# A change to a kernel

A Trainium2 kernel in raw Bass. Each change is traced through the code before it is run; then its result is given, and at the end why.

## The inputs

From the reference program:

~~~python
kernel_name = 'mk_perceiver_d1_seqx_r8_b7f3fa'
~~~

The reference program's inputs, by name, type and shape:

~~~text
x: float32 [16, 64, 128]
ctx_1024: float32 [16, 1601, 128]
L0_xattn_Wq: float32 [128, 128]
L0_xattn_bq: float32 [128]
L0_xattn_Wk: float32 [128, 128]
L0_xattn_bk: float32 [128]
L0_xattn_Wv: float32 [128, 128]
L0_xattn_bv: float32 [128]
L0_xattn_Wo: float32 [128, 128]
L0_xattn_bo: float32 [128]
L0_attn_ln1_w: float32 [128]
L0_attn_ln1_b: float32 [128]
L0_attn_ln2_w: float32 [128]
L0_attn_ln2_b: float32 [128]
L0_attn_in_proj_w: float32 [644, 128]
L0_attn_conv_w: float32 [384, 4]
L0_attn_conv_b: float32 [384]
L0_attn_dt_bias: float32 [4]
L0_attn_A_log: float32 [4]
L0_attn_D_param: float32 [4]
L0_attn_norm_w: float32 [256]
L0_attn_out_proj_w: float32 [128, 256]
L0_attn_fc_w: float32 [512, 128]
L0_attn_fc_b: float32 [512]
L0_attn_proj_w: float32 [128, 512]
L0_attn_proj_b: float32 [128]
L0_ffn_centroid: float32 [8, 128]
L0_ffn_Wg: float32 [8, 128, 342]
L0_ffn_bg: float32 [8, 342]
L0_ffn_W1: float32 [8, 128, 342]
L0_ffn_b1: float32 [8, 342]
L0_ffn_W2: float32 [8, 342, 128]
L0_ffn_b2: float32 [8, 128]
~~~

## The kernel

This version passes the check below. Parts that the changes do not touch are left out, as marked.

~~~python
from contextlib import ExitStack
import concourse.bass as bass
from concourse import mybir
ALU = mybir.AluOpType
ACT = mybir.ActivationFunctionType
AX = mybir.AxisListType
F32 = mybir.dt.float32
BF16 = mybir.dt.bfloat16
P = 128
B, LQ, LK = 16, 64, 1601
H, HD = 16, 8
T = B * LQ
NT = T // P
EPS = 1e-5
G = 4
GH = H // G
PAIR = 2 * HD
TERM = 3 * PAIR
HALVES = (0, 64)
NK = (LK + P - 1) // P
CH = 401
LKP = NK * P
LKS = 1632
VW, VH = GH * HD + 2, GH - 1
# ... lines 25 to 34 stand in the diff
V_BK, V_BQ, V_LN1W, V_LN1B, V_LN2W, V_LN2B = 0, 1, 5, 6, 7, 8
V_CW, V_CB, V_D, V_NW, V_FCB = 9, 21, 24, 26, 28
V_BQL = 32
NV = 36
R_BV, R_BO, R_PB, R_ALOG, R_DTB = 0, 128, 256, 384, 388
NR = 392
MH = 4
E, NH, HT = 8, 3, 114
DT_LAST = 15
def keys_of(k):
    return min(P, LK - k * P)
def units_at(i, k):
    found = []
    for b in (i + 1, i + 2):
        lead = {1: 0, 2: 3}.get(b)
        found += [(b, u) for u in range(16) if 1 <= b < B and NK * i + k == (
            NK * (b - 2) + UNIT_STEPS[u] if lead is None else NK * (b - 1) - lead + (lead + 8) * u // 16)]
    return found
def sums_at(i, k):
    return [(b, s) for b in (i - 1, i) if b >= 0 for s in range(NK) if NK * (b - i) + SUM_STEPS[s] == k]
def keys_at(i, k):
# ... lines 56 to 62 stand in the diff
    found += [("s", p, at - 5 * p) for p in range(3) if at in (5 * p, 5 * p + 1)]
    return found + [("o", p, 0) for p in range(3) if at == 5 * p + 4]
TOKENS = (0, P, 512, T)
SPARE_FIRST = [("v", 0, j) for j in range(4)] + [("k", 1, c) for c in range(4)] + [("x", 1, 0), ("x", 2, 0)]
SPARE_FIRST += [("q", 1, 0), ("q", 1, 1)]
SPARE_LATER = [("q", 1, 2), ("q", 1, 3)] + [("v", 1, 0), ("v", 1, 1), ("q", 2, 0), ("q", 2, 1), ("v", 1, 2),
               ("v", 1, 3), ("q", 2, 2), ("q", 2, 3)] + [("k", 2, c) for c in range(4)]
SPARE = {what: n for n, what in enumerate(SPARE_FIRST + SPARE_LATER)}
QUERIES_OF = {2: ("q", 1, G - 1), 8: ("q", 2, G - 1)}
LATE_Q = [what for what in SPARE_FIRST + SPARE_LATER if what[0] == "q"]
def ring_order():
    order = [("k", 0, 0), ("k", 0, 1), ("x", 0, 0), ("q", 0, 0)]
    order += [("m", 0, u) for u in range(16)] + [("t", 0, 0), ("v", 2, 0), ("v", 2, 1)]
    for i in range(B):
        for k in range(NK):
            order += [("k",) + half for half in keys_at(i, k) if half[1] == 0]
            order += [("m",) + unit for unit in units_at(i, k)[:1]]
            if k == V_STEP and 0 < i < B - 2:
                order += [("v", i + 2, half) for half in range(2)]
            order += [("k",) + half for half in keys_at(i, k) if half[1] == 1]
            order += [("m",) + unit for unit in units_at(i, k)[1:]]
            if k == turn_step(i) and i + 1 < B:
                order += [("t", i + 1, 0)]
            order += [what for what in tail_at(i, k) if what[0] != "w" and what[2] == 0]
    return order
# ... lines 88 to 94 stand in the diff
EMPTIED = {what: emptied(what) for what in ring_order()}
HOLDERS = ring_order()
def spend(pe, out, lhs, rhs, times):
    for _ in range(times):
        pe.matmul(out, lhs, rhs, start=True, stop=True)
def attention(nc, A, keep):
    with ExitStack() as ctx:
        def sb(name, shape, dt=F32):
            return ctx.enter_context(nc.sbuf_tensor(name, shape, dt))
        def pb(name, shape, dt=F32):
            return ctx.enter_context(nc.psum_tensor(name, shape, dt))
        def sem(name):
            return ctx.enter_context(nc.semaphore(name))
        wq = sb("wq", [P, G, P])
        wkv = sb("wkv", [P, 2, P])
        wkv_hi = sb("wkv_hi", [P, 2, P], BF16)
        wkv_lo = sb("wkv_lo", [P, 2, P], BF16)
        one = sb("one", [P, 1])
        nident = sb("nident", [P, P])
        bq_exp = sb("bq_exp", [P, G])
        stats = sb("stats", [P, NT, 6])
        mean_var = sb("mean_var", [P, NT, 2])
        rstd = sb("rstd", [P, NT])
        shift_x = sb("shift_x", [P, NT])
        xn = sb("xn", [P, NT, P])
        xnT = sb("xnT", [P, T])
        root_of_one = sb("root_of_one", [P, 1])
        q_terms = sb("q_terms", [P, G, T], BF16)
        ctx_in = sb("ctx_in", [P, 2, LK])
        ctx_hi = sb("ctx_hi", [P, 2, LKP], BF16)
        ctx_lo = sb("ctx_lo", [P, 2, LKP], BF16)
        k_full = sb("k_full", [P, 4 * CH])
        k_hi = sb("k_hi", [P, LKS], BF16)
        k_lo = sb("k_lo", [P, LKS], BF16)
        k_stack = sb("k_stack", [P, NSLOT, G, LKS], BF16)
        q_cur = sb("q_cur", [P, NQ, G, 2, LQ], BF16)
        values = sb("values", [P, NSLOT, NK, G * VW])
        probs = sb("probs", [P, NPROB, H * LQ])
        half_max = sb("half_max", [P, 2, 2, G, 4])
        row_max = sb("row_max", [P, 16])
        ones_in = sb("ones_in", [2 * NSLOT * G, LKS], BF16)
        shift_hi = sb("shift_hi", [16, P], BF16)
        shift = sb("shift", [16, P], BF16)
        o_tok, oT = xn[:, 0:4, :], xn[:, 4:8, :]
        sel_in = xnT[0:3 * MH, 0:MH * P]
        o_rden = sb("o_rden", [P, 2, H])
        wide = pb("wide", [P, 2, 1024])
        score = pb("score", [P, NSCORE, 512])
        sums = pb("sums", [P, 512])
        q_full = keep.sums
        s_x = sem("s_x")
        s_const = sem("s_const")
        s_wkv = sem("s_wkv")
        s_later = sem("s_later")
        s_ctx = [sem(f"s_ctx{i}") for i in range(2)]
        s_ones = sem("s_ones")
        s_one = sem("s_one")
        s_wsplit = sem("s_wsplit")
        s_init = sem("s_init")
        s_stat = sem("s_stat")
        s_sqrt = sem("s_sqrt")
        s_xn = sem("s_xn")
        s_norm = sem("s_norm")
        s_head = sem("s_head")
        s_low0 = sem("s_low0")
        s_klo0 = sem("s_klo0")
        s_ident = sem("s_ident")
        s_wq = sem("s_wq")
        s_nident = sem("s_nident")
        s_qhigh0 = sem("s_qhigh0")
        s_qlow = sem("s_qlow")
        s_spare = sem("s_spare")
        s_spare_out = sem("s_spare_out")
        s_first = sem("s_first")
        s_splithi = sem("s_splithi")
        s_split = sem("s_split")
        s_wide = sem("s_wide")
        s_by_act = sem("s_by_act")
        s_by_dve = sem("s_by_dve")
        s_khi0 = sem("s_khi0")
        s_khi = sem("s_khi")
        s_klo = sem("s_klo")
        s_stack = [[sem(f"s_stack{i}_{pair}") for pair in range(2)] for i in range(NSLOT)]
# ... lines 178 to 184 left out
        s_pv = sem("s_pv")
# ... lines 186 to 197 left out
        def is_empty(e, what):
            act_did, count = EMPTIED[what]
            e.wait_ge(s_by_act if act_did else s_by_dve, count)
# ... lines 201 to 205 left out
        def filled(e, what):
            e.wait_ge(s_wide, RING[what] + 1)
            return RING[what] % 2
# ... lines 209 to 215 left out
        def stack_lies(e, b, pair):
            e.wait_ge(s_stack[b % NSLOT][pair], N_STACK * (b // NSLOT + 1))
        @block.sync
        def _(sp):
# ... lines 220 to 232 left out
            def at_step(i, k):
                if i >= 1:
                    sp.wait_ge(s_score, 2 * (NK * i + k))
# ... lines 236 to 257 left out
            def stack(i, b):
                n = b % NSLOT
                if b >= NSLOT:
                    sp.wait_ge(s_score, 2 * NK * (b - NSLOT + 1))
# ... lines 262 to 277 left out
            def load_experts(i, k, m, r):
                if m < 2:
                    sp.wait_ge(s_split, B - 1)
# ... lines 281 to 287 left out
            for i in range(-2, B):
                if i == -2:
                    first_stack()
                elif i + 2 < B:
# ... lines 292 to 298 left out
                if 4 <= i + 5 < B:
                    load(i, i + 5, (0, 1))
                if i == B - 4:
                    sp.dma_start(sel_in, A["sel"].rearrange("k h c -> k (h c)")).then_inc(s_selin, 16)
                if i == B - 4:
# ... lines 304 to 306 left out
                if i == B - 3:
# ... lines 308 to 310 left out
                if 1 <= i + 1 < B:
                    put_shift(i + 1)
                if 4 <= i + 5 < B:
                    load(i, i + 5, (2, 3))
                if i == B - 4:
                    for r in range(1, 4):
                        load_experts(i, 9 + r, 1, r)
                if i == B - 3:
# ... lines 319 to 322 left out
        def _(pool):
# ... lines 324 to 359 left out
            def lay_queries(b):
                if b >= NQ:
                    pool.wait_ge(s_score, 2 * NK * (b - NQ + 1))
# ... lines 363 to 381 left out
            for what in LATE_Q[0:G]:
# ... lines 383 to 386 left out
            for what in LATE_Q[G:]:
                low_queries(what)
            for i in range(B):
                if i + 4 < B:
                    split(i + 4)
                if i + PREFETCH < B:
# ... lines 393 to 422 left out
        def _(pe):
# ... lines 424 to 437 left out
            def first_queries():
                w = half_free(pe, ("q", 0, 0))
                is_empty(pe, ("x", 0, 0))
                for g in range(G):
                    last = pe.matmul(wide[:, w, P * g:P * g + P], wq[:, g, :], xnT[:, 0:P], start=True, stop=True)
                last.then_inc(s_wide, 1)
            def make_spare(what):
                kind, b, j = what
                out = fill_spare(what)
                if kind == "v":
                    for k in range(4 * j, min(4 * j + 4, NK)):
# ... lines 449 to 452 left out
                elif kind == "k":
# ... lines 454 to 458 left out
                elif kind == "x":
# ... lines 460 to 466 left out
            def keys(b, half):
# ... lines 468 to 472 left out
                for c in range(2):
                    at = CH * (2 * half + c)
                    last = product3(wide[:, w, 512 * c:512 * c + CH], wkv_hi[:, 0, :], wkv_lo[:, 0, :],
                                    ctx_hi[:, n, at:at + CH], ctx_lo[:, n, at:at + CH])
                last.then_inc(s_wide, 1)
            def vals(b, half):
                n, w = b % 2, half_free(pe, ("v", b, half))
                for k in range(7 * half, 7 + 6 * half):
                    at = P * (k - 7 * half)
                    ks = slice(k * P, k * P + P)
                    last = product3(wide[:, w, at:at + P], ctx_hi[:, n, ks], ctx_lo[:, n, ks],
                                    wkv_hi[:, 1, :], wkv_lo[:, 1, :])
                last.then_inc(s_wide, 1)
            def maxima(b, u):
                g, part = u // 4, u % 4
                n, w = b % NSLOT, half_free(pe, ("m", b, u))
# ... lines 489 to 493 left out
                for p, half in enumerate(HALVES):
                    last = pe.matmul(wide[:, w, 512 * p:512 * p + CH],
# ... lines 496 to 498 left out
            def turn_max(b):
                w = half_free(pe, ("t", b, 0))
                pe.wait_ge(s_rowmax, 2 * (b + 1))
                pe.matmul(wide[0:16, w, 0:P], row_max[:, :], nident[:], start=True, stop=True).then_inc(s_wide, 1)
            def turn_sums(p, t):
# ... lines 504 to 507 left out
                for j in range(GH):
                    at = P * (GH * t + j)
                    last = pe.transpose(wide[:, w, at:at + P],
# ... lines 511 to 513 left out
            def turn_tokens(p):
                w = half_free(pe, ("o", p, 0))
                pe.wait_ge(s_otok, p + 1)
                for t in range(2):
                    last = pe.transpose(wide[:, w, P * t:P * t + P], o_tok[:, 2 * (p % 2) + t, :], keep.ident[:])
                last.then_inc(s_wide, 1)
            def project_tokens(p):
# ... lines 521 to 524 left out
                for t in range(2):
                    last = pe.matmul(wide[:, w, 512 + P * t:512 + P * t + P], oT[:, 2 * (p % 2) + t, :], keep.wo[:],
                                     start=True, stop=True)
                last.then_inc(s_att, 1)
            def scores(b, k):
                n, m, step = b % NSLOT, keys_of(k), NK * b + k
# ... lines 531 to 534 left out
                if step == 0:
                    pe.wait_ge(s_spare_out, len(SPARE))
                if 2 * step + 1 >= NSCORE:
                    pe.wait_ge(s_exp, 2 * step + 1 - NSCORE + 1)
                for g in range(G):
                    for p, half in enumerate(HALVES):
                        last = pe.matmul(score[0:m, (2 * step + p) % NSCORE, P * g:P * g + P],
                                         k_stack[half:half + TERM + 2, n, g, k * P:k * P + m],
                                         q_cur[half:half + TERM + 2, b % NQ, g].rearrange("p h q -> p (h q)"),
                                         start=True, stop=True)
                        if g == G - 1:
                            last.then_inc(s_score, 1)
            def sum_values(b, k):
                n, m, slot = b % NSLOT, keys_of(k), (NK * b + k) % NPROB
                if k == 0:
                    if b < 2:
                        spare_emptied(pe, ("v", b, 3))
                    else:
                        is_empty(pe, ("v", b, 1))
                    if b:
                        pe.wait_ge(s_sums, b)
                pe.wait_ge(s_exp, 2 * (NK * b + k) + 2)
                for c, (first, heads) in enumerate(((0, VH), (VH, 1))):
                    for g in range(G):
                        q = (GH * g + first) * LQ
                        last = pe.matmul(sums[32 * g:32 * g + 32, first * LQ:(first + heads) * LQ],
                                         values[0:m, n, k, VW * g + 2 * c:VW * g + 2 * c + 32],
                                         probs[0:m, slot, q:q + heads * LQ],
                                         start=(k == 0 and c == 0), stop=(k == NK - 1), skip_group_check=True)
                last.then_inc(s_pv, 1)
            pe.wait_ge(s_wsplit, 2)
            pe.wait_ge(s_init, 3)
            keys(0, 0)
            keys(0, 1)
            pe.wait_ge(s_ident, 16)
            w = half_free(pe, ("x", 0, 0))
            turned_tokens(wide[:, w, :], 0).then_inc(s_wide, 1)
            pe.wait_ge(s_wq, 16)
            first_queries()
            for what in SPARE_FIRST:
                make_spare(what)
            for u in range(16):
                maxima(0, u)
                if u < 10:
                    make_spare(SPARE_LATER[u])
                elif u >= 12:
                    make_spare(SPARE_LATER[u - 2])
            pe.wait_ge(s_nident, 16)
            turn_max(0)
            for half in range(2):
                vals(2, half)
            for i in range(B):
                for k in range(NK):
                    scores(i, k)
                    units = units_at(i, k)
                    for b, half in keys_at(i, k):
                        if half == 0:
                            keys(b, half)
                    if k in SUMS_BEFORE_MAXIMA:
                        for b, s in sums_at(i, k):
                            sum_values(b, s)
                    if units:
                        maxima(*units[0])
                    if k == V_STEP and 0 < i < B - 2:
                        for half in range(2):
                            vals(i + 2, half)
                    for b, half in keys_at(i, k):
                        if half == 1:
                            keys(b, half)
                    if k not in SUMS_BEFORE_MAXIMA:
                        for b, s in sums_at(i, k):
                            sum_values(b, s)
                    for unit in units[1:]:
                        maxima(*unit)
                    if k == turn_step(i) and i + 1 < B:
                        turn_max(i + 1)
                    for kind, p, t in tail_at(i, k):
                        if kind == "s":
                            turn_sums(p, t)
                        elif kind == "o":
                            turn_tokens(p)
                        else:
                            project_tokens(p)
            sum_values(B - 1, NK - 2)
            sum_values(B - 1, NK - 1)
            is_empty(pe, ("s", 2, 0))
            spend(pe, wide[:, RING["s", 2, 0] % 2, 0:512], ctx_hi[:, 0, 0:P], ctx_hi[:, 0, P:P + 512], 9)
        @block.scalar
        def _(act):
            for to, of in ((keep.vecs, A["vecs"]), (keep.marks, A["marks"])):
                act.dma_start(to[:], of).then_inc(s_const, 16)
            act.dma_start(keep.ident[:], A["ident"]).then_inc(s_ident, 16)
            act.dma_start(wq[:], A["wq"]).then_inc(s_wq, 16)
            act.dma_start(nident[:], A["nident"]).then_inc(s_nident, 16)
            act.wait_ge(s_one, 1)
            nc.scalar.activation(root_of_one[:], one[:], ACT.Sqrt)
            for half, there in enumerate((s_head, s_ctx[0])):
                ks = slice(2 * CH * half, min(2 * CH * half + 2 * CH, LK))
                act.wait_ge(there, 16)
                nc.scalar.copy(ctx_hi[:, 0, ks], ctx_in[:, 0, ks]).then_inc(s_first, 1)
            def first_keys(half):
                w = filled(act, ("k", 0, half))
                nc.scalar.activation(k_hi[:, 2 * CH * half:2 * CH * half + 2 * CH].rearrange("p (c k) -> p c k", c=2),
                                     wide[:, w, :].rearrange("p (c k) -> p c k", c=2)[:, :, 0:CH], ACT.Identity,
                                     bias=keep.vecs[:, V_BK:V_BK + 1]).then_inc(s_khi0, 1)
            def normalise(t):
                nc.scalar.activation(xn[:, t, :], keep.x[:, t, :], ACT.Identity, bias=shift_x[:, t:t + 1],
                                     scale=rstd[:, t:t + 1]).then_inc(s_xn, 1)
            def first_high():
                w = filled(act, ("q", 0, 0))
                for g in range(G):
                    last = nc.scalar.activation(q_terms[:, g, 0:P], wide[:, w, P * g:P * g + P], ACT.Identity,
                                                bias=keep.vecs[:, V_BQL + g:V_BQL + g + 1],
                                                scale=keep.marks[:, M_LOW:M_LOW + 1])
                last.then_inc(s_qhigh0, 1)
            def empty_spare(what):
                kind, b, j = what
                spare_made(act, what)
                src = spare_bank(what)
                if kind == "v":
                    nk = min(4, NK - 4 * j)
                    to = values[:, b % NSLOT, 4 * j:4 * j + nk, :].rearrange("p k (g c) -> p k g c", g=G)
                    for k in range(nk):
                        last = nc.scalar.copy(to[:, k, :, 1:VW - 1],
                                              src[:, P * k:P * k + P].rearrange("p (g c) -> p g c", g=G))
                elif kind == "k":
                    if j == 0 and b > 1:
                        act.wait_ge(s_klo, b - 1)
                    last = nc.scalar.activation(k_full[:, CH * j:CH * j + CH], src[:, 0:CH], ACT.Identity,
                                                bias=keep.vecs[:, V_BK:V_BK + 1])
                else:
                    toks = slice(TOKENS[b], TOKENS[b + 1])
                    got = src[:, 0:toks.stop - toks.start]
                    if kind == "x":
                        last = nc.scalar.copy(xnT[:, toks], got)
                    else:
                        nc.scalar.activation(q_terms[:, j, toks], got, ACT.Identity,
                                             bias=keep.vecs[:, V_BQL + j:V_BQL + j + 1],
                                             scale=keep.marks[:, M_LOW:M_LOW + 1]).then_inc(s_qhigh0, 1)
                        act.wait_ge(s_qhigh0, 2 + LATE_Q.index(what))
                        last = nc.scalar.activation(q_full[:, j, toks], got, ACT.Identity,
                                                    bias=keep.vecs[:, V_BQ + j:V_BQ + j + 1])
                last.then_inc(s_spare_out, 1)
            act.wait_ge(s_const, 16 * 2)
            act.wait_ge(s_init, 5)
            first_keys(0)
            first_keys(1)
            act.wait_ge(s_stat, 2 * NT + 2)
            nc.scalar.activation(rstd[:], rstd[:], ACT.Sqrt).then_inc(s_sqrt, 1)
            act.wait_ge(s_norm, 1)
            normalise(0)
            w = filled(act, ("x", 0, 0))
            nc.scalar.copy(xnT[:, 0:P], wide[:, w, 0:P]).then_inc(s_by_act, 1)
            for t in range(1, 4):
                normalise(t)
            first_high()
            for t in range(4, NT):
                normalise(t)
            for what in SPARE_FIRST:
                empty_spare(what)
            nc.scalar.activation(bq_exp[:], keep.vecs[:, V_BQL:V_BQL + G], ACT.Exp)
            for what in SPARE_LATER:
                empty_spare(what)
            act.wait_ge(s_qcur, 2)
            act.wait_ge(s_shift, 1)
            for p, half in enumerate(HALVES):
                act.dma_start(q_cur[half + TERM:half + TERM + 2, 0].rearrange("p g h q -> p (g h q)"),
                              shift[8 * p:8 * p + 8, :]).then_inc(s_shin, 16)
            def keys_out(b, half):
                w = filled(act, ("k", b, half))
                src = wide[:, w, :].rearrange("p (c k) -> p c k", c=2)[:, :, 0:CH]
                if half == 0 and b > 1:
                    act.wait_ge(s_klo, b - 1)
# ... lines 708 to 713 stand in the diff
                    act.wait_ge(s_qlow, len(LATE_Q))
                nc.scalar.copy(keep.sums[:, :, b * LQ:b * LQ + LQ],
                               sums[:, 0:GH * LQ].rearrange("p (j q) -> p j q", j=GH)).then_inc(s_sums, 1)
            for i in range(B):
                for k in range(NK):
                    m, step = keys_of(k), NK * i + k
                    for p in range(2):
                        act.wait_ge(s_score, 2 * step + p + 1)
                        if p == 0 and step >= NPROB:
                            act.wait_ge(s_pv, step - NPROB + 1)
                        nc.scalar.activation(
# ... lines 725 to 734 stand in the diff
        @block.vector
        def _(dve):
            dve.memset(values[:].rearrange("p n k (g c) -> p (n k g) c", c=VW)[:, :, 0:VW:VW - 1],
                       1.0).then_inc(s_init, 1)
            for buf in (ctx_hi, ctx_lo):
                dve.memset(buf[:, :, LK:LKP], 0.0).then_inc(s_init, 1)
            for buf in (k_hi, k_lo):
                dve.memset(buf[:, LK:LKS], 0.0).then_inc(s_init, 1)
            dve.memset(ones_in[:], 1.0).then_inc(s_init, 1)
            for half, there in enumerate((s_head, s_ctx[0])):
                ks = slice(2 * CH * half, min(2 * CH * half + 2 * CH, LK))
                dve.wait_ge(there, 16)
                dve.wait_ge(s_first, half + 1)
                dve.tensor_tensor(ctx_lo[:, 0, ks], ctx_in[:, 0, ks], ctx_hi[:, 0, ks],
                                  ALU.subtract).then_inc(s_low0, 1)
            def first_low_keys(half):
                w = filled(dve, ("k", 0, half))
                dve.wait_ge(s_khi0, half + 1)
                ks = slice(2 * CH * half, 2 * CH * half + 2 * CH)
                dve.scalar_tensor_tensor(
                    out=k_lo[:, ks].rearrange("p (c k) -> p c k", c=2),
                    in0=wide[:, w, :].rearrange("p (c k) -> p c k", c=2)[:, :, 0:CH],
                    scalar=keep.vecs[:, V_BK:V_BK + 1], in1=k_hi[:, ks].rearrange("p (c k) -> p c k", c=2),
                    op0=ALU.add, op1=ALU.subtract).then_inc(s_klo0, 1)
                dve.wait_ge(s_klo0, half + 1)
                dve.sem_inc(s_by_dve, 1)
            dve.wait_ge(s_x, 16)
            for t in range(NT):
                dve.bn_stats(stats[:, t, :], keep.x[:, t, :]).then_inc(s_stat, 1)
            dve.wait_ge(s_const, 16 * 2)
            dve.wait_ge(s_init, 6)
            first_low_keys(0)
            for t in range(NT):
                dve.wait_ge(s_stat, t + 1)
                dve.bn_aggr(mean_var[:, t, :], stats[:, t, :]).then_inc(s_stat, 1)
            dve.wait_ge(s_stat, 2 * NT)
            dve.tensor_scalar(rstd[:], mean_var[:, :, 1], EPS, None, ALU.add).then_inc(s_stat, 1)
            dve.wait_ge(s_stat, 2 * NT + 1)
            dve.reciprocal(rstd[:], rstd[:]).then_inc(s_stat, 1)
            dve.wait_ge(s_sqrt, 1)
            dve.scalar_tensor_tensor(out=shift_x[:], in0=mean_var[:, :, 0], scalar=-1.0, in1=rstd[:],
                                     op0=ALU.mult, op1=ALU.mult).then_inc(s_norm, 1)
            first_low_keys(1)
            w = filled(dve, ("q", 0, 0))
            dve.wait_ge(s_qhigh0, 1)
            for g in range(G):
                last = dve.scalar_tensor_tensor(
                    out=q_terms[:, g, 0:P], in0=wide[:, w, P * g:P * g + P],
                    scalar=keep.vecs[:, V_BQ + g:V_BQ + g + 1], in1=q_terms[:, g, 0:P],
                    op0=ALU.add, op1=ALU.subtract)
# ... lines 785 to 792 stand in the diff
            def maximum(b, u):
                w = filled(dve, ("m", b, u))
                dve.tensor_reduce(half_max[:, b % 2, :, u // 4, u % 4],
                                  wide[:, w, :].rearrange("p (c k) -> p c k", c=2)[:, :, 0:CH],
                                  AX.X, ALU.max).then_inc(s_by_dve, 1)
            def row_maxima(b):
                dve.wait_ge(s_by_dve, EMPTIED["m", b, 15][1])
                if b:
                    dve.wait_ge(s_wide, RING["t", b - 1, 0] + 1)
                for p in range(2):
                    dve.tensor_reduce(row_max[:, 8 * p:8 * p + 8].rearrange("p (a g) -> p a g", a=2),
                                      half_max[:, b % 2, p].unsqueeze(1).to_broadcast([P, 2, G, 4]),
                                      AX.X, ALU.max).then_inc(s_rowmax, 1)
            def shifts(b):
                w = filled(dve, ("t", b, 0))
                if b:
                    dve.wait_ge(s_shin, 32 * b)
                dve.tensor_copy(shift_hi[:, :], wide[0:16, w, 0:P]).then_inc(s_neg, 1)
                dve.wait_ge(s_neg, b + 1)
                dve.scalar_tensor_tensor(out=shift[:, :], in0=shift_hi[:, :],
                                         scalar=keep.marks[0:16, M_SIGN:M_SIGN + 1], in1=wide[0:16, w, 0:P],
                                         op0=ALU.mult, op1=ALU.add).then_inc(s_shift, 1)
                dve.wait_ge(s_shift, b + 1)
                dve.sem_inc(s_by_dve, 1)
            small = [0]
            def count(ins):
                small[0] += 1
                ins.then_inc(s_small, 1)
            def settle():
                dve.wait_ge(s_small, small[0])
            def divide(p):
                w, both = filled(dve, ("s", p, 0)), slice(2 * (p % 2), 2 * (p % 2) + 2)
                r = o_rden[:].rearrange("p t (g j) -> p t g j", j=GH)
                o = o_tok[:, both, :].rearrange("p t (g j c) -> p t g j c", g=G, j=GH)
                raw = wide[:, w, :].rearrange("p (t j g c) -> p t g j c", t=2, j=GH, g=G)
                if p == 0:
                    dve.wait_ge(s_later, 7 * 16)
                if p >= 2:
                    dve.wait_ge(s_wide, RING["o", p - 2, 0] + 1)
                count(dve.reciprocal(r[:, :, :, 0:VH], raw[:, :, :, 0:VH, 0]))
                count(dve.reciprocal(r[:, :, :, VH], raw[:, :, :, VH, 31]))
                settle()
                for j in range(GH):
                    at = 1 + HD * j - 2 * (j // VH)
                    count(dve.tensor_tensor(o[:, :, :, j, :], raw[:, :, :, j, at:at + HD],
                                            r[:, :, :, j].unsqueeze(3).to_broadcast([P, 2, G, HD]), ALU.mult))
                settle()
                dve.sem_inc(s_by_dve, 1)
                dve.tensor_tensor(o_tok[:, both, :], o_tok[:, both, :],
                                  keep.rows[:, R_BV:R_BV + P].unsqueeze(1).to_broadcast([P, 2, P]),
                                  ALU.add).then_inc(s_otok, 1)
            def tokens_out(p):
                w = filled(dve, ("o", p, 0))
                if p >= 2:
                    dve.wait_ge(s_att, p - 1)
                dve.tensor_copy(oT[:, 2 * (p % 2):2 * (p % 2) + 2, :].rearrange("p t c -> p (t c)"),
                                wide[:, w, 0:2 * P]).then_inc(s_oturned, 1)
            def residual(p):
                w, both = RING["o", p, 0] % 2, slice(2 * p, 2 * p + 2)
                if p == 0:
                    dve.wait_ge(s_xbias, 1)
                dve.wait_ge(s_att, p + 1)
                count(dve.tensor_tensor(keep.x[:, both, :], keep.x[:, both, :],
                                        wide[:, w, 512:512 + 2 * P].rearrange("p (t c) -> p t c", t=2), ALU.add))
                settle()
                dve.sem_inc(s_by_dve, 1)
                for t in range(2 * p, 2 * p + 2):
                    count(dve.bn_stats(keep.stats[:, t, :], keep.x[:, t, :]))
            def last_moments():
                settle()
                for t in range(4):
                    count(dve.bn_aggr(keep.mean_var[:, t, :], keep.stats[:, t, :]))
                settle()
                var, a, both, w = (keep.mean_var[:, 0:4, 1], keep.rstd12[:, 0, 0:4], keep.rstd12[:, 1, 0:4],
                                   keep.var12[:, 0:4])
                count(dve.tensor_scalar(a, var, EPS, None, ALU.add))
                settle()
                count(dve.reciprocal(a, a))
                settle()
                count(dve.tensor_tensor(w, var, a, ALU.mult))
                settle()
                count(dve.tensor_scalar(w, w, EPS, None, ALU.add))
                settle()
                count(dve.reciprocal(w, w))
                settle()
                count(dve.tensor_tensor(both, w, a, ALU.mult))
            for u in range(16):
                maximum(0, u)
            row_maxima(0)
            shifts(0)
            for half in range(2):
                vals_out(2, half)
            for i in range(B):
                for k in range(NK):
                    units = units_at(i, k)
                    for b, u in units[:1]:
# ... lines 889 to 897 stand in the diff
                            row_maxima(b)
                    if k == turn_step(i) and i + 1 < B:
                        shifts(i + 1)
                    for kind, p, t in tail_at(i, k):
                        if kind == "s":
                            if t == 1:
                                divide(p)
                        elif kind == "o":
                            tokens_out(p)
                        else:
                            residual(p)
            last_moments()
            dve.wait_ge(s_by_dve, EMPTIED["o", 2, 0][1])
            dve.wait_ge(s_small, small[0])
def mamba_mlp(nc, A, keep):
    with ExitStack() as ctx:
        def sb(name, shape, dt=F32):
            return ctx.enter_context(nc.sbuf_tensor(name, shape, dt))
        def pb(name, shape, dt=F32):
            return ctx.enter_context(nc.psum_tensor(name, shape, dt))
        def sem(name):
            return ctx.enter_context(nc.semaphore(name))
        rows, vecs, ident = keep.rows, keep.vecs, keep.ident
        o_tok = sb("o_tok2", [P, 2, P])
        o_rden = sb("o_rden2", [P, 2, H])
        oT = sb("oT2", [P, 2, P])
        x1 = keep.x
        u = sb("u", [P, NT, P])
        v = sb("v", [P, NT, P])
        vT = sb("vT", [P, T])
        stats, mean_var, rstd12, var12 = keep.stats, keep.mean_var, keep.rstd12, keep.var12
        rstd = sb("rstd2", [P, NT])
        conv = sb("conv", [P, 4, T])
        xbc = sb("xbc", [P, 4, T])
        zg = sb("zg", [P, 2, T])
        dt_x = sb("dt_x", [P, NT, MH])
        dt_a = sb("dt_a", [P, NT, MH])
        dt_e = sb("dt_e", [P, NT, MH])
        dt_u = sb("dt_u", [P, NT, MH])
        dt_l = sb("dt_l", [P, NT, MH])
        dt_m = sb("dt_m", [P, NT, MH])
        dt = sb("dt", [P, NT, MH])
        decay = sb("decay", [P, NT, MH])
        a_exp = sb("a_exp", [P, MH])
        sel, ident_bf, delta, wout_n = keep.sel, keep.ident_bf, keep.delta, keep.wout
        decay_parts = sb("decay_parts", [P, NT, 3 * MH], BF16)
        decay_rest = sb("decay_rest", [P, NT, MH])
        decayT = sb("decayT", [3 * MH, T], BF16)
        decay_all = sb("decay_all", [P, 2, 8 * LQ])
        gain = sb("gain", [P, 2, 8 * LQ])
        mix = sb("mix", [P, NT, MH, LQ])
        root_of = sb("root_of", [P, 1])
        y = sb("y", [P, 2, T])
        rms = sb("rms", [P, NT])
        y1 = sb("y1", [P, NT, P])
        ones = sb("ones", [P, 1])
        dtx = keep.sums[:, 0:2, :].rearrange("p c (t k) -> p (c t) k", k=2 * P)
        y_sq = keep.sums[:, 2:4, :]
        hid = conv
        ps = pb("ps", [P, 3, 1024])
        pt = pb("pt", [P, 2, 512])
        names = ("w turn o ot otc att x1 st var sq u ln vt vtc dtp dts dte mm conv silu zin zsil "
                 "ones dp dpt dpc tsp cen dots tap bc bcc scan cb mix xt dtx ya yc ysq out r rq y1 "
                 "fc gelu pr")
        s = {n: sem("t_" + n) for n in names.split()}
        block = ctx.enter_context(nc.Block())
        def tok(t):
            return slice(t * P, t * P + P)
        def half(h):
            return slice(512 * h, 512 * h + 512)
        def bank(n):
            return ps[:, n // 2, half(n % 2)] if n < 6 else pt[:, n - 6, :]
        MM_BANK = ((2, 3, 4), (5, 0, 1))
        Z_BANK = ((4, 7), (6, 5))
        FC_BANK = ((2, 3, 4, 6), (7, 0, 1, 5))
        TURN_BANK = (4, 6)
        CB_SLOT, YA_SLOT = 2, (0, 1)
        SPREAD_BANK = (2, 3, 2, 3)
        RMS_BANK = (0, 7)
        def cb_out(t):
# ... lines 978 to 1183 left out
        def _(act):
# ... lines 1185 to 1200 left out
            nc.scalar.copy(oT[:].rearrange("p t c -> p (t c)"), bank(6)[:, 0:2 * P]).then_inc(s["otc"], 1)
# ... lines 1202 to 1205 left out
            def conv_silu(h):
                for c in range(4):
                    act.wait_ge(s["conv"], 3 * h + min(c, 2) + 1)
                    m, src = (P, conv[:, c, half(h)]) if c < 2 else (64, conv[64 * (c - 2):64 * (c - 1), 2, half(h)])
                    nc.scalar.activation(xbc[0:m, c, half(h)], src, ACT.Silu).then_inc(s["silu"], 1)
# ... lines 1211 to 1228 left out
            nc.scalar.copy(decayT[:], ps[0:3 * MH, 1, :]).then_inc(s["dpc"], 1)
            gate_silu(0)
            act.wait_ge(s["ones"], 1)
            for c in range(4):
# ... lines 1233 to 1237 left out
                nc.scalar.copy(decay_all[:, c % 2, :], bank(SPREAD_BANK[c])).then_inc(s["bcc"], 1)
# ... lines 1239 to 1262 left out
            for h in range(2):
                root(5 + h, rstd[:, 4 * h:4 * h + 4])
                if h == 0:
                    act.wait_ge(s["vt"], 5)
                    nc.scalar.copy(keep.tT[:, half(0)], bank(TURN_BANK[0])).then_inc(s["vtc"], 1)
            act.wait_ge(s["vt"], 6)
            nc.scalar.copy(keep.tT[:, half(1)], bank(TURN_BANK[1])).then_inc(s["vtc"], 1)
        @block.vector
        def _(dve):
# ... lines 1272 to 1281 left out
            def moments(src, h, ahead=None):
                for t in range(4 * h, 4 * h + 4):
                    if ahead:
                        ahead(t)
                    count(dve.bn_stats(stats[:, t, :], src[:, t, :]))
# ... lines 1287 to 1290 left out
            def norm_request(src, h, ahead=None):
                moments(src, h, ahead)
# ... lines 1293 to 1295 left out
            def norm_apply(src, h, n, scales):
                dve.wait_ge(s["sq"], n)
                for t in range(4 * h, 4 * h + 4):
                    dve.tensor_scalar(v[:, t, :], src[:, t, :], mean_var[:, t, 0:1], scales[:, t:t + 1],
                                      ALU.subtract, ALU.mult).then_inc(s["ln"], 1)
            dve.memset(ones[:], 1.0).then_inc(s["ones"], 1)
            def divide_last():
                dve.wait_ge(s["turn"], 1)
                r = o_rden[:].rearrange("p t (g j) -> p t g j", j=GH)
                o = o_tok[:].rearrange("p t (g j c) -> p t g j c", g=G, j=GH)
                raw = ps[:, 1, :].rearrange("p (t j g c) -> p t g j c", t=2, j=GH, g=G)
# ... lines 1307 to 1309 left out
                for j in range(GH):
                    at = 1 + HD * j - 2 * (j // VH)
                    count(dve.tensor_tensor(o[:, :, :, j, :], raw[:, :, :, j, at:at + HD],
                                            r[:, :, :, j].unsqueeze(3).to_broadcast([P, 2, G, HD]), ALU.mult))
# ... lines 1314 to 1341 left out
            def convolve(h, c):
                dve.wait_ge(s["tap"], 3 * h + c + 1)
                src = bank(MM_BANK[h][c]).rearrange("p (b q) -> p b q", q=LQ)
                dst = conv[:, c, half(h)].rearrange("p (b q) -> p b q", q=LQ)
                cw = vecs[:, V_CW + 4 * c:V_CW + 4 * c + 4]
                for k in range(1, 4):
                    settle()
                    ins = dve.scalar_tensor_tensor(out=dst[:, :, k:], in0=src[:, :, 0:LQ - k],
                                                   scalar=cw[:, 3 - k:4 - k], in1=dst[:, :, k:],
# ... lines 1351 to 1480 left out
def experts(nc, A, keep, out):
    with ExitStack() as ctx:
# ... lines 1483 to 1647 left out
        def _(act):
            def route(step):
# ... lines 1650 to 1652 left out
                if step == 3:
                    act.wait_ge(s["weT"], 1)
                    for h in range(2):
                        nc.scalar.copy(weT[:, 4 * h:4 * h + 4, :].rearrange("p t c -> p (t c)"),
                                       small[0:E, h, :]).then_inc(s["wtc"], 1)
            def high(e, h, par, n):
                act.wait_ge(s["hid"], e * 6 + (3 * h + n + 3))
                nc.scalar.copy(hid_hi[:, par, h, n, :], hid[:, n, :]).then_inc(s["hi"], 1)
            def gates(e, h, par, prev, before):
                if h == 0:
                    nc.scalar.copy(gate_bias[:, par, :], bgu[:, bass.ds(e, 1), 0, :].rearrange(
# ... lines 1664 to 1810 left out
def lay_out(a):
# ... lines 1812 to 1814 left out
    wq = np.zeros((P, G, 2, 4, 2, HD), f)
    bq = np.zeros((2, 4, 2, HD, G), f)
    wq[:, :, :, :3] = g["xattn_Wq"].T.reshape(P, G, 2, 1, 2, HD)
    bq[:, :3] = g["xattn_bq"].reshape(G, 2, 1, 2, HD).transpose(1, 2, 3, 4, 0)
# ... lines 1819 to 1830 left out
    vecs = np.concatenate([
        cols(bk.reshape(-1)), bq.reshape(P, G), cols(g["attn_ln1_w"]), cols(g["attn_ln1_b"]),
        cols(g["attn_ln2_w"]), cols(g["attn_ln2_b"]), conv, cols(g["attn_conv_b"]),
        cols(np.repeat(g["attn_D_param"], 64)), cols(g["attn_norm_w"]), cols(g["attn_fc_b"]),
        np.where(marks[:, M_LOW:M_LOW + 1] > 0, bq.reshape(P, G), 0).astype(f)], 1)
# ... lines 1836 to 1838 left out
    return {
# ... lines 1840 to 1849 left out
        "wq": wq.reshape(P, G, P),
# ... lines 1851 to 1861 left out
def kernel(**inputs):
# ... lines 1863 to 1867 left out
    aps = {k: nc.dram_tensor(f"in_{k}", v.shape, F32, kind="ExternalInput").ap()
           for k, v in arrays.items()}
    out = nc.dram_tensor("out_0", (T, P), F32, kind="ExternalOutput").ap()
    program(nc, aps, out)
    r = run_bass_kernel_spmd(nc, [{f"in_{k}": v for k, v in arrays.items()}], core_ids=[0])
    return np.asarray(r.results[0]["out_0"]).reshape(B, LQ, P)
~~~

## The check

Each version is built for the chip and then run in the instruction-level simulator with its race detector on. The run must end, and the outputs must be finite and agree with the reference within bounds. A version can fail by a data race, a semaphore race, a deadlock, NaN or inf, wrong values, a read of memory that it has not written, or a refusal by the build. The simulator fills memory that was never written with NaN and refuses most reads of bytes that still belong to an earlier tile. The race detector takes semaphore waits and drains, with what follows from them, as order. Queue order serves between TensorE's matmuls and transposes, except in the row-tile case below; on another engine it does not order a compute instruction's write after an earlier compute instruction's read, whatever the distance. It also counts as data races, when nothing orders them, two engines on one PSUM bank and 32-partition quadrant, reads included; two matmuls from different row tiles of one tiling mode into one bank and quadrant; and two Pool instructions in which different Q7 cores both read or both write the same 16 partitions, the cores being counted from each operand's start partition. A wait on an engine's compute instruction covers its earlier compute instructions. Most reads of SBUF or PSUM bytes last written under another tensor's name are refused, padding included.

## Change 1, to the kernel above

~~~diff
--- before.py
+++ after.py
@@ -25,10 +25,10 @@
 NPROB, NSCORE, NSLOT, NQ = 4, 3, 3, 4
 PREFETCH = 3
 M_LOW, M_SIGN, M_FIRST = 2, 3, 4
-V_STEP, K_STEPS = 5, (4, 7)
-UNIT_STEPS = (8, 9, 9, 10, 11, 12, 13, 13, 14, 15, 15, 16, 17, 18, 19, 20)
-SUM_STEPS = (2, 2, 3, 4, 6, 6, 8, 9, 10, 11, 12, 13, 14)
-SUMS_BEFORE_MAXIMA = (1, 3, 10)
+V_STEP, K_STEPS = 3, (7, 8)
+UNIT_STEPS = (8, 10, 10, 11, 12, 13, 13, 14, 15, 17, 17, 17, 18, 19, 20, 21)
+SUM_STEPS = (4, 4, 5, 5, 6, 7, 9, 10, 11, 12, 13, 14, 15)
+SUMS_BEFORE_MAXIMA = (1, 2, 5, 6, 11)
 P_STEPS, C_STEPS = (3, 6), (8, 9, 11, 12)
 TAIL = 10
 NSPARE = 4
@@ -56,7 +56,7 @@
     steps = K_STEPS if i else (9, 11)
     return [(i + PREFETCH, steps.index(k))] if k in steps and i + PREFETCH < B else []
 def turn_step(i):
-    return 8 if i else 10
+    return 9 if i else 10
 def tail_at(i, k):
     at = NK * (i - B + 2) + k - TAIL
     found = [("w", p, 0) for p in range(3) if at == 5 * p + 5]
@@ -88,7 +88,7 @@
 RING = {what: n for n, what in enumerate(ring_order())}
 def by_act(what):
     kind, b, _ = what
-    return kind == "x" or kind == "k" and b > 0
+    return kind == "x" or kind == "k" and b > 0 or kind == "v" and b > 2
 def emptied(what):
     n = sum(by_act(o) == by_act(what) for o in ring_order()[:RING[what] + 1])
     return by_act(what), n
@@ -708,6 +708,13 @@
                 nc.scalar.activation(k_full[:, 2 * CH * half:2 * CH * half + 2 * CH].rearrange(
                     "p (c k) -> p c k", c=2), src, ACT.Identity,
                     bias=keep.vecs[:, V_BK:V_BK + 1]).then_inc(s_by_act, 1)
+            def vals_out(b, half):
+                w, nk = filled(act, ("v", b, half)), 7 - half
+                if half == 0:
+                    act.wait_ge(s_pv, NK * (b - NSLOT + 1))
+                src = wide[:, w, 0:P * nk].rearrange("p (k g c) -> p k g c", k=nk, g=G)
+                dst = values[:, b % NSLOT, 7 * half:7 * half + nk, :].rearrange("p k (g c) -> p k g c", g=G)
+                nc.scalar.copy(dst[:, :, :, 1:VW - 1], src).then_inc(s_by_act, 1)
             def sums_out(b):
                 act.wait_ge(s_pv, NK * (b + 1))
                 if b == 0:
@@ -725,10 +732,13 @@
                             probs[0:m, step % NPROB, :].rearrange("r (g p c) -> r p g c", g=G, p=2)[:, p],
                             score[0:m, (2 * step + p) % NSCORE, :].rearrange("r (g c) -> r g c", g=G), ACT.Exp,
                             scale=HD ** -0.5).then_inc(s_exp, 1)
-                        if i >= 1 and k == 1 and p == 0:
+                        if i >= 1 and k == 2 and p == 1:
                             sums_out(i - 1)
+                        if k == V_STEP and 0 < i < B - 2 and p == 1:
+                            for half in range(2):
+                                vals_out(i + 2, half)
                         for b, half in keys_at(i, k):
-                            if half == p:
+                            if half == 1 - p:
                                 keys_out(b, half)
             sums_out(B - 1)
             nc.scalar.activation(root_of_one[:], one[:], ACT.Sqrt)
@@ -785,8 +795,6 @@
             last.then_inc(s_by_dve, 1)
             def vals_out(b, half):
                 w, nk = filled(dve, ("v", b, half)), 7 - half
-                if half == 0 and b >= NSLOT:
-                    dve.wait_ge(s_pv, NK * (b - NSLOT + 1))
                 src = wide[:, w, 0:P * nk].rearrange("p (k g c) -> p k g c", k=nk, g=G)
                 dst = values[:, b % NSLOT, 7 * half:7 * half + nk, :].rearrange("p k (g c) -> p k g c", g=G)
                 dve.tensor_copy(dst[:, :, :, 1:VW - 1], src).then_inc(s_by_dve, 1)
@@ -889,9 +897,6 @@
                         maximum(b, u)
                         if u == 15:
                             row_maxima(b)
-                    if k == V_STEP and 0 < i < B - 2:
-                        for half in range(2):
-                            vals_out(i + 2, half)
                     for b, u in units[1:]:
                         maximum(b, u)
                         if u == 15:
~~~

### Trace

1. The diff, hunk by hunk.
 - Constants: `V_STEP` 5→3, `K_STEPS` (4,7)→(7,8), new `UNIT_STEPS`, `SUM_STEPS`, `SUMS_BEFORE_MAXIMA`. They set the order of work on the two `wide` halves and the steps of `sum_values`.
 - `turn_step`: 8→9 for i>0.
 - `by_act`: "v" with b>2 now counts on `s_by_act`.
 - ACT gains `vals_out`: reads `wide`, writes `values`, waits `s_pv`, increments `s_by_act`.
 - ACT loop: `sums_out` moves to k=2, p=1; `vals_out` at `V_STEP`, p=1; `keys_out` uses half == 1-p.
 - DVE `vals_out` loses its `s_pv` wait.
 - DVE loop loses its `vals_out` block.

2. Is the ring order still that of PE and of the two emptiers? `ring_order` and the PE loop place k half 0, the first unit, v, k half 1, remaining units, t and tail alike. For i≥1, ACT does v at step 3 (p=1), k half 0 at step 7 (p=1) and k half 1 at step 8 (p=0). For i=0, the keys fall at steps 9 and 11. These match the ring order, and `emptied` recomputes both counts. DVE keeps `vals_out(2, half)` only; b=2 is not >2, so its increment stays on `s_by_dve`. The counts agree.

3. Do the units come before their turn? For b≥3, `UNIT_STEPS[15]`=21 is k=8 of i=b-1, and the turn is at k=9. For b=2, the last unit is at 13-3+11·15//16=20, so i=1, k=7. For b=1, the last is at 8·15//16=7 of i=0, before 10. At k=8 the list is [(i+1,15),(i+2,0)], so `units[:1]` completes the batch first. `half_max[b % 2]` is rewritten from i=b-2, k=8, after `shifts(b-2)` at i=b-3, k=9 (k=10 when b=3). That `shifts` waited for the turn, which waits on `s_rowmax`. Ordered.

4. Is the new ACT write of `values` ordered and legal? For b=3, at i=1, ACT waits `s_pv` ≥ 13·(3-3+1)=13, so batch 0, the earlier holder of slot 0, has been summed. The middle trip b=9 waits 91; the last, b=15 at i=13, waits 169. Each covers batch b-3. The reader `sum_values(b, 0)` waits `is_empty(pe, ("v", b, 1))`, now on `s_by_act`. `filled` orders the PSUM read after the matmuls. The columns 1 to 32 leave the ones columns alone. ScalarE may read PSUM and write SBUF by the Trainium skill's PSUM page, and the copy's 4-D patterns have equal shapes. The DVE wait removed would have applied only to b≥3, which DVE no longer serves.

5. Can ACT and PE block each other in a middle batch? ACT's wait before exp(S) is `s_pv` ≥ S-3, that is, sum S-4 done. The positions of s=0..12 are 4,4,5,5,6,7,9,10,11,12,13,14,15, so the lag is at most 4.
 - At (i,0), exp needs s=9 of i-1, placed at (i-1,12).
 - At (i,3), it needs s=12 of i-1, placed at (i,2).
 - At (i,4), it needs s=0, issued by PE in that step after scores(i,4) and one maximum. That score needs exp only through (i,3), p=0.

 `sums_out(i-1)` at (i,2), p=1 needs `s_pv`=13i; PE issues s=12 at (i,2), ahead of any maximum of that step since 2 is in `SUMS_BEFORE_MAXIMA`. `sum_values(i,0)` at (i,4) then finds `s_sums` ≥ i. `vals_out` at (i,3) needs 13i again, already met. Maxima at (i,4) reuse the v halves, which ACT empties after exp(i,3). No cycle in the steady state.

6. Do the keys block? `keys_out` half 1 at (i,8), p=0 waits for PE's `keys` in step 8. Before it PE does unit 15, whose half was last used by k half 0 and is emptied by ACT at (i,7), p=1. The exps through step 8 need `s_pv` up to 13i+5, met by s=4 at step 6. PE does not wait for exp(i,8), p=1 there. Closed on the printed lines; the `s_klo` producer in Pool is left out.

7. Is every sum issued in the last batch? `sums_at(i, k)` places (b,s) where `NK * (b - i) + SUM_STEPS[s] == k`, and k runs 0..12.
 - For b=15, i can only be 15, because `for i in range(B)` ends there.
 - s=0..9 have positions 4..12 and are issued.
 - s=10 has 13, s=11 has 14 and s=12 has 15; all three would fall in an i=16 that does not exist.

 After the loop PE prints only `sum_values(B - 1, NK - 2)` and `sum_values(B - 1, NK - 1)`: s=11 and s=12. Under the old tuple s=10 stood at 12, so two trailing calls were enough. Now `sum_values(15, 10)` is issued nowhere.

8. What does the missing call do? Each `sum_values` adds one through `last.then_inc(s_pv, 1)`. Batches 0..14 give 195, since their late sums fall in i=1..15. Batch 15 gives 10 in the loop and 2 after it, so the final value is 207. Does ACT reach its end? The last exp step is 207 and waits `s_pv` ≥ 207-4+1=204; the loop has supplied 205, so it passes. Then `sums_out(B - 1)` executes `act.wait_ge(s_pv, NK * (b + 1))` = 13·16 = 208. The printed increment site can give no more than 207. ACT waits for ever, and the last copy to `keep.sums` never runs.

9. Could another fault come first? The remaining printed moves closed in steps 2 to 6: `wide` reuse by `EMPTIED`, `values` by `s_pv`, `sums` by `s_sums`. In the final batch the dropped sum leaves no unordered access: PE's own order covers s=11 and s=12, and each waits for its exp. Wrong sums cannot reach an output, because ACT stops before copying them. The Pool waits for `split` are partly left out, but they were not edited, and the vals they would follow are issued earlier than before.

10. Weighing: the riskiest new access, ACT's write into `values`, is closed by `act.wait_ge(s_pv, NK * (b - NSLOT + 1))`. The certain fault is the sum for batch 15, tile 10, moved past the loop with only two trailing calls left. It holds on every schedule: `s_pv` stops at 207 against a wait for 208. The forecast is a hang in ScalarE's final `sums_out`.

Verdict before the run: it deadlocks (chance of passing: 2 in 100).

### Result

The version deadlocked.

~~~text
DeadlockException: Deadlock detected!
simulate(): machine quiescent with 8 timeline(s) still parked — deadlock:
  The program has branches, so an instruction said to be still to come may never run.
  Core 0: ACT is stuck at I-7818 (TensorCopy, kernel.py:722): s_pv (Sem146) is 207 and must be >= 208. Everything found on this core that adds to it has run; PE I-6480 (Matmult, kernel.py:560) is the last in program order.
  Core 0: PL is stuck at I-8667 (EventSemaphore, just before kernel.py:997): barrier_Pool_Activation_PE_DVE_SP_gather (Sem96) is 3 and must be >= 4. ACT I-8658 (Drain, just before kernel.py:1193) would add 1, but comes 4 instructions after I-7818, where ACT is stuck; 8 more instructions would add to it.
  Core 0: PE is stuck at I-8661 (EventSemaphore, just before kernel.py:1007): barrier_Pool_Activation_PE_DVE_SP_release (Sem97) is 0 and must be >= 1. PL I-8668 (EventSemaphore, just before kernel.py:997) would add 4, but comes 1 instruction after I-8667, where PL is stuck; 2 more instructions would add to it.
  Core 0: DVE is stuck at I-8663 (EventSemaphore, just before kernel.py:1306): barrier_Pool_Activation_PE_DVE_SP_release (Sem97) is 0 and must be >= 1. PL I-8668 (EventSemaphore, just before kernel.py:997) would add 4, but comes 1 instruction after I-8667, where PL is stuck; 2 more instructions would add to it.
  ... the rest is left out
~~~

## Trying a fix

Steps 7 and 8 found it: the message's ACT wait is `sums_out(B - 1)`, with `s_pv` 207 against 208, and the missing increment is that of `sum_values(15, 10)`. The other parked engines follow from ACT. The repair owes that third trailing sum, ahead of the stopping one.

~~~diff
--- before.py
+++ after.py
@@ -616,4 +616,5 @@
                         else:
                             project_tokens(p)
+            sum_values(B - 1, NK - 3)
             sum_values(B - 1, NK - 2)
             sum_values(B - 1, NK - 1)
~~~

Batch 15 now gives ten sums in the loop and three after it, so `s_pv` reaches 208 and ScalarE copies a complete `sums`. The added call waits for `s_exp` 412, which ACT reaches without it: exp 207 needs only `s_pv` 204. Its slot in `probs` is not overwritten again. The remaining risk is a race or a wrong value from the moved work that the hang hid, mainly around left-out Pool and DMA waits; the printed orders close. Chance of passing: 90 in 100.

The patched version passed the check.

The run confirms the missing call: all waits are met and the outputs agree with the reference; the patched version was not run on a chip. The patch cures the fault, since it adds the absent tile sum and its increment, and it gives up no part of the change. The trailing calls are still written by hand, so another shift of `SUM_STEPS` needs a new count. The printed lines show no other place to mend.

## Why change 1 failed

`sums_at` lets a batch's late sums fall into the next batch's steps, and the last batch has no next one. Every position in `SUM_STEPS` of 13 or more therefore needs its own call after the loop. Before the change only s=11 and s=12 stood there, with s=10 at 12, so the two calls sufficed. A chip would hang as well, since the Trainium skill's page on debugging hangs lists an unsatisfiable semaphore wait as a cause.

The trace in hindsight. Steps 7 and 8 decided it, and both hold. Step 8's recount of ACT's last exp also holds: ACT passes it and stops only in `sums_out`.

Step 6 leaves the Pool producer of `s_klo` open and step 9 leaves part of the `split` waits open, since those lines are left out. The first run settles that PE, DVE and ACT got through all batches before the stop, and the patched version passed the check with the rest of the moved work unchanged.

To carry over. When a software-pipelining table is shifted, count for the last batch which entries fall past the loop's end and check that the hand-written calls after the loop cover each of them exactly once, then compare the semaphore total with the final wait.
